# A change to a kernel

A Trainium2 kernel in raw Bass. Each change is traced through the code before it is run; then its result is given, and at the end why.

## The inputs

From the reference program:

~~~python
kernel_name = 'mk_gnn_resnorm_d2_gnn_r32_6052f0'
~~~

The reference program's inputs, by name, type and shape:

~~~text
x: float32 [3125, 128]
src: int32 [103125]
dst: int32 [103125]
edge_attr_20: float32 [103125, 20]
edge_weight: float32 [103125]
L0_gnn_W_in: float32 [128, 128]
L0_gnn_b_in: float32 [128]
L0_gnn_Wf1: float32 [20, 128]
L0_gnn_bf1: float32 [128]
L0_gnn_Wf2: float32 [128, 128]
L0_gnn_bf2: float32 [128]
L0_gnn_Wo1: float32 [128, 128]
L0_gnn_bo1: float32 [128]
L0_gnn_Wo2: float32 [128, 128]
L0_gnn_bo2: float32 [128]
L1_gnn_W1_w: float32 [128, 128]
L1_gnn_W1_b: float32 [128]
L1_gnn_W2_w: float32 [128, 128]
L1_gnn_W2_b: float32 [128]
L1_gnn_Watt_w: float32 [128, 128]
L1_gnn_Watt_b: float32 [128]
L1_gnn_a: float32 [256, 1]
~~~

## The kernel

This version passes the check below. Parts that the changes do not touch are left out, as marked.

~~~python
from contextlib import ExitStack
import concourse.bass as bass
from concourse import mybir
F32 = mybir.dt.float32
BF16 = mybir.dt.bfloat16
I32 = mybir.dt.int32
I16 = mybir.dt.int16
U8 = mybir.dt.uint8
ALU = mybir.AluOpType
ACT = mybir.ActivationFunctionType
AX = mybir.AxisListType.X
P = 128
N, D = 3125, 128
# ... lines 14 to 21 left out
E, RBF = 103125, 20
# ... lines 23 to 26 left out
HALF = 512
TQ = HALF // P
# ... lines 29 to 50 left out
GS = (0, 27, 54, 81, NG)
NS = len(GS) - 1
KS = (10, 10, 10, 8)
KM = max(KS)
SEG = [g * TG for g in GS]
TS = [SEG[s + 1] - SEG[s] for s in range(NS)]
TB = -(-NT // P)
OB = -(-NB // 4)
R2 = 32 + NB
RMAX = 24
LN2 = 0.6931471805599453
EPS = 1e-5
SLOPE = 0.2
LOW = -1e30
def build(nc, a, out):
    ctx = ExitStack()
    with ctx:
        def sb(name, shape, dt=F32):
            return ctx.enter_context(nc.sbuf_tensor(name, shape, dt))
        def sem(name):
            return ctx.enter_context(nc.semaphore(name))
        def sems(name, n):
            return [sem(f"{name}{k}") for k in range(n)]
        def dram(name, shape, dt=F32):
            return nc.dram_tensor(name, shape, dt).ap()
        table = [dram(f"edge_rows{s}", [(TS[s] + KS[s]) * P, RW]) for s in range(NS)]
        h_table = dram("h_table", [NP, 3 * D], BF16)
        h_rows = h_table.rearrange("n (k d) -> (n k) d", d=D)
        dst16 = dram("dst16", [EP], I16)
        cf_parts = dram("cf_parts", [3, TQ * D], BF16)
        passed = sem("passed")
        def stand_alone(eng):
            eng.sem_inc(passed, 1)
        ps_v = ctx.enter_context(nc.psum_tensor("ps_v", [P, 2, 512], F32))
        ps_wh = ctx.enter_context(nc.psum_tensor("ps_wh", [P, 2, 2, 512], F32))
        ps_d = ctx.enter_context(nc.psum_tensor("ps_d", [P, 2, 512], F32))
        ps_all = [ps_wh[:, k // 2, k % 2, :] for k in range(4)] + [ps_d[:, 0, :], ps_d[:, 1, :], ps_v[:, 0, :]]
        ps_v_flat = ps_v[:, :, :].rearrange("p a n -> p (a n)")
        ps_d_flat = ps_d[:, :, :].rearrange("p a n -> p (a n)")
        ident = sb("ident", [P, P])
        iota_i = sb("iota_i", [P, P], I32)
        iota_f = sb("iota_f", [P, P])
        pcol_i = sb("pcol_i", [P, 1], I32)
        pcol = sb("pcol", [P, 1])
        third = sb("third", [P, 1])
        pmod = sb("pmod", [P, 1])
        ones = sb("ones", [P, P])
        ones_row = sb("ones_row", [1, 512])
# ... lines 99 to 105 stand in the diff
        w1x = sb("w1x", [P, MR])
        w2 = sb("w2", [P, D])
        watt_t = sb("watt_t", [P, D])
        att2 = sb("att2", [P, 2])
        att_sum = sb("att_sum", [P, 1])
        batt = sb("batt", [P, 1])
        bo1 = sb("bo1", [P, 1])
        b_in = sb("b_in", [1, D])
        bf2 = sb("bf2", [1, D])
        bo2 = sb("bo2", [1, D])
        b1x = sb("b1x", [1, MR])
        b2 = sb("b2", [1, D])
        c2row = sb("c2row", [1, D])
        cf_row = sb("cf_row", [1, D])
        cf_left = sb("cf_left", [1, D])
        cf_split = sb("cf_split", [1, 3, TQ, D], BF16)
        cf3 = sb("cf3", [3, TQ * D], BF16)
        wa2b = sb("wa2b", [P, P])
        agg_t = sb("agg_t", [P, NP])
        edges = ctx.enter_context(ExitStack())
        def held(name, shape, dt=F32):
            return edges.enter_context(nc.sbuf_tensor(name, shape, dt))
        win_i = held("win_i", [P, NWIN], I32)
        win_off = held("win_off", [P, NWIN])
        src_col = held("src_col", [P, NT], I32)
        lo_f = held("lo_f", [P, NT])
        pos = held("pos", [P, NT], I32)
        bases = held("bases", [1, NS * NB], I32)
        bases_f = held("bases_f", [1, NS * NB])
        tot_row = held("tot_row", [1, NS * NB])
        tot_all = held("tot_all", [P, NS * NB])
        rounds = held("rounds", [1, 1], I32)
        slot = held("slot", [P, NS, KM])
        away = held("away", [P, NS, NB, KM])
        w_col = held("w_col", [P, NT])
        dst_lo = held("dst_lo", [NG, 1])
        dst_hi = held("dst_hi", [NG, 1])
        lo_row = held("lo_row", [1, NG])
        span = held("span", [1, NG])
        span_max = held("span_max", [1, 1])
        reached = held("reached", [1, NWIN])
        extra = held("extra", [1, 1])
        top = held("top", [1, 1])
        base_row = held("base_row", [1, NG])
        ctrl = held("ctrl", [1, NG + 1], I32)
        base_b = held("base_b", [P, NG])
        base_p = held("base_p", [P, NG])
        def window(first, w):
            start = nc.s_assert_within((first + w * WN) * 3, 0, (NP - WN) * 3, skip_runtime_bounds_check_because=(
                "base_row is at most NP - WN * (number of windows)"))
            return bass.ds(start, 3 * WN)
        def off_slots():
            for s in range(NS):
                ins = nc.vector.tensor_tensor(away[:, s, :, 0:KS[s]],
                                              slot[:, s, 0:KS[s]].unsqueeze(1).to_broadcast([P, NB, KS[s]]),
                                              tot_all[:, s * NB:(s + 1) * NB].unsqueeze(2).to_broadcast([P, NB, KS[s]]),
                                              ALU.is_ge)
            return ins
        def need(eng, s, count):
            if not isinstance(count, int) or count > 0:
                eng.wait_ge(s, count)
        def value(eng, ap, hi, lo=0):
            return eng.value_load(ap, min_val=lo, max_val=hi)
        with ExitStack() as prep:
            def tmp(name, shape, dt=F32):
                return prep.enter_context(nc.sbuf_tensor(name, shape, dt))
# ... lines 172 to 177 left out
            lo_in = tmp("lo_in", [NG, WG], I32)
            hi_in = tmp("hi_in", [NG, WG], I32)
            consts_in = sem("consts_in")
            edges_in = sem("edges_in")
            flats_in = sem("flats_in")
            x_in = sem("x_in")
            range_in = sem("range_in")
            range_fill = sem("range_fill")
            wrote = sem("wrote")
            cf_back = sem("cf_back")
            pool_made = sem("pool_made")
            zero_made = sem("zero_made")
            w1x_zero = sem("w1x_zero")
            flat_cast = sem("flat_cast")
            h_mm = sem("h_mm")
            h_hi = sem("h_hi")
            h_rest = sem("h_rest")
            h_mid = sem("h_mid")
            h_lo = sem("h_lo")
            small = sem("small")
            small_mm = sem("small_mm")
            cf_ready = sem("cf_ready")
            n_consts = 0
            block = prep.enter_context(nc.Block())
            row = lambda ap: ap.rearrange("(a n) -> a n", a=1)
            col = lambda ap: ap.rearrange("(n a) -> n a", a=1)
            dst_rows = a["dst_row"].rearrange("(g n) -> g n", g=NG)
            tail = E - (NG - 1) * WG
            @block.sync
            def _(sp):
                sp.dma_start(x_t[:], a["x_t"]).then_inc(x_in, 16)
                sp.dma_start(w_in[:], a["L0_gnn_W_in"]).then_inc(x_in, 16)
                sp.dma_start(b_in[:], row(a["L0_gnn_b_in"])).then_inc(x_in, 16)
                sp.dma_start(flat_dst[:], a["dst_row"].rearrange("(p t) -> p t", p=P)).then_inc(flats_in, 16)
                sp.wait_ge(range_fill, 2)
                for t in (lo_in, hi_in):
                    sp.dma_start(t[0:NG - 1, :], dst_rows[0:NG - 1, :]).then_inc(range_in, 16)
                    sp.dma_start(t[NG - 1:NG, 0:tail], dst_rows[NG - 1:NG, 0:tail]).then_inc(range_in, 16)
                sp.wait_ge(flat_cast, 1)
                sp.dma_start(dst16.rearrange("(p t) -> p t", p=P), flat_dst16[:]).then_inc(wrote, 16)
                sp.wait_ge(zero_made, 1)
                for s in range(NS):
                    sp.dma_start(table[s][TS[s] * P:(TS[s] + KS[s]) * P, :].rearrange("(p r) d -> p (r d)", p=P),
                                 zero[:, 0:KS[s] * RW]).then_inc(wrote, 16)
                sp.wait_ge(cf_ready, 3)
                sp.dma_start(cf_parts, cf_split[:, :, :, :].rearrange("a k c d -> a k (c d)")).then_inc(cf_back, 16)
                sp.wait_ge(cf_back, 16)
                sp.dma_start(cf3[:], cf_parts).then_inc(cf_back, 16)
                sp.wait_ge(h_lo, NC)
                sp.dma_start(h_table.rearrange("(b p) f -> p b f", p=P), h3[:, :, :]).then_inc(wrote, 16)
# ... lines 228 to 234 stand in the diff
                (watt_t[:], a["watt_t"]), (batt[:], col(a["L1_gnn_Watt_b"])), (att2[:], a["att2"]),
                (w2[:], a["L1_gnn_W2_w"]), (b2[:], row(a["L1_gnn_W2_b"])),
            ]
            n_consts = len(CONST_LOADS) + 2
            @block.scalar
            def _(act):
                for dst, src in CONST_LOADS:
                    act.dma_start(dst, src).then_inc(consts_in, 16)
                for dst, src in ((src_col, "src_col"), (w_col, "w_col")):
                    act.dma_start(dst[:, 0:NT], a[src]).then_inc(edges_in, 16)
                act.wait_ge(w1x_zero, 2)
                act.dma_start(w1x[:, 0:D], a["L1_gnn_W1_w"]).then_inc(consts_in, 16)
                act.dma_start(b1x[:, 0:D], row(a["L1_gnn_W1_b"])).then_inc(consts_in, 16)
                for c in range(NC):
                    act.wait_ge(h_mm, c + 1)
                    nc.scalar.activation(h3[:, c * CB:(c + 1) * CB, 0:D],
                                         ps_v_flat[:, 0:CN].rearrange("p (b d) -> p b d", d=D),
                                         ACT.Copy).then_inc(h_hi, 1)
                    act.wait_ge(h_rest, c + 1)
                    nc.scalar.activation(h3[:, c * CB:(c + 1) * CB, D:2 * D], h_left[:, :, :],
                                         ACT.Copy).then_inc(h_mid, 1)
            @block.gpsimd
            def _(pool):
                nc.gpsimd.memset(ident[:], 0.0).then_inc(pool_made, 1)
                pool.wait_ge(pool_made, 1)
                nc.gpsimd.affine_select(out=ident[:], in_=ident[:], compare_op=ALU.not_equal, fill=1.0, base=0,
                                        pattern=[[-1, P]], channel_multiplier=1).then_inc(pool_made, 1)
                nc.gpsimd.iota(iota_i[:], [[1, P]], base=0, channel_multiplier=0).then_inc(pool_made, 1)
                nc.gpsimd.iota(pcol_i[:], [[1, 1]], base=0, channel_multiplier=1).then_inc(pool_made, 1)
                nc.gpsimd.iota(win_i[:], [[WN, NWIN]], base=0, channel_multiplier=0).then_inc(pool_made, 1)
                nc.gpsimd.memset(zero[:], 0.0).then_inc(zero_made, 1)
            @block.tensor
            def _(pe):
                pe.wait_ge(x_in, 48)
                pe.wait_ge(small, 1)
                for c in range(NC):
                    if c:
                        need(pe, h_rest, c)
                    for b in range(CB):
                        o = ps_v_flat[:, b * P:(b + 1) * P]
                        k = (c * CB + b) * P
                        nc.tensor.matmul(o, x_t[:, k:k + P], w_in[:], start=True, stop=False)
                        mm = nc.tensor.matmul(o, ones_row[:, 0:P], b_in[:], start=False, stop=True)
                    mm.then_inc(h_mm, 1)
                pe.wait_ge(consts_in, 16 * n_consts)
                pe.wait_ge(small, 3)
                pe.wait_ge(pool_made, 5)
                s = ps_wh[:, 0, 0, :]
                nc.tensor.matmul(s[0:1, 0:D], neg_ln2[:], wf2[:], start=True, stop=False)
                nc.tensor.matmul(s[0:1, 0:D], ones_row[:, 0:1], bf2[:], start=False, stop=True)
                nc.tensor.matmul(s[0:1, D:2 * D], neg_ln2[:], wo2[:], start=True, stop=False)
                nc.tensor.matmul(s[0:1, D:2 * D], ones_row[:, 0:1], bo2[:], start=False, stop=True)
                nc.tensor.matmul(s[:, 256:258], watt_t[:], att2[:], start=True, stop=True)
                nc.tensor.matmul(s[0:1, 260:261], batt[:], att_sum[:], start=True, stop=True).then_inc(small_mm, 1)
                pe.wait_ge(small, 5)
                r = ps_wh[:, 0, 1, :]
                nc.tensor.matmul(r[0:1, 0:NG], dst_lo[:], ident[0:NG, 0:NG], start=True, stop=True)
                nc.tensor.matmul(r[0:1, P:P + NG], dst_hi[:], ident[0:NG, 0:NG], start=True,
                                 stop=True).then_inc(small_mm, 1)
                pe.wait_ge(small, 15)
                nc.tensor.matmul(r[:, 256:256 + NG], ones_row[:, 0:P], base_row[:], start=True,
                                 stop=True).then_inc(small_mm, 1)
            @block.vector
            def _(dve):
                done = [0]
                def link(ins):
                    done[0] += 1
                    ins.then_inc(small, 1)
                    dve.wait_ge(small, done[0])
                link(nc.vector.memset(ones_row[:], 1.0))
                nc.vector.memset(lo_in[:], N - 1).then_inc(range_fill, 1)
                nc.vector.memset(hi_in[:], 0).then_inc(range_fill, 1)
                nc.vector.memset(w1x[:], 0.0).then_inc(w1x_zero, 1)
                nc.vector.memset(b1x[:], 0.0).then_inc(w1x_zero, 1)
                nc.vector.memset(ones[:], 1.0)
                nc.vector.memset(ones3[:], 1.0)
                link(nc.vector.memset(neg_ln2[:], -LN2))
                dve.wait_ge(flats_in, 16)
                nc.vector.tensor_copy(flat_dst16[:], flat_dst[:]).then_inc(flat_cast, 1)
                dve.wait_ge(consts_in, 16 * n_consts)
                link(nc.vector.tensor_tensor(att_sum[:], att2[:, 0:1], att2[:, 1:2], ALU.add))
                for c in range(NC):
                    dve.wait_ge(h_hi, c + 1)
                    if c:
                        need(dve, h_mid, c)
                        need(dve, h_lo, c)
                    nc.vector.tensor_tensor(h_left[:, :, :], ps_v_flat[:, 0:CN].rearrange("p (b d) -> p b d", d=D),
                                            h3[:, c * CB:(c + 1) * CB, 0:D], ALU.subtract).then_inc(h_rest, 1)
                    dve.wait_ge(h_mid, c + 1)
                    dve.wait_ge(h_rest, c + 1)
                    nc.vector.tensor_tensor(h3[:, c * CB:(c + 1) * CB, 2 * D:3 * D], h_left[:, :, :],
                                            h3[:, c * CB:(c + 1) * CB, D:2 * D], ALU.subtract).then_inc(h_lo, 1)
                dve.wait_ge(range_in, 64)
                link(nc.vector.tensor_reduce(dst_lo[:], lo_in[:], AX, ALU.min))
                link(nc.vector.tensor_reduce(dst_hi[:], hi_in[:], AX, ALU.max))
                dve.wait_ge(pool_made, 5)
                nc.vector.tensor_copy(iota_f[:], iota_i[:])
                nc.vector.tensor_copy(win_off[:], win_i[:])
                link(nc.vector.tensor_copy(pcol[:], pcol_i[:]))
                link(nc.vector.tensor_scalar(third[:], pcol[:], 1.0 / 3, -1.0 / 3, ALU.mult, ALU.add))
                dve.wait_ge(small_mm, 2)
                r = ps_wh[:, 0, 1, :]
                link(nc.vector.tensor_copy(lo_row[:], r[0:1, 0:NG]))
                link(nc.vector.tensor_tensor(span[:], r[0:1, P:P + NG], lo_row[:], ALU.subtract))
                link(nc.vector.tensor_reduce(span_max[:], span[:], AX, ALU.max))
                link(nc.vector.tensor_scalar(reached[:, 1:NWIN], win_off[0:1, 1:NWIN], span_max[:, 0:1], None, ALU.is_le))
                link(nc.vector.tensor_reduce(extra[:], reached[:, 1:NWIN], AX, ALU.add))
                link(nc.vector.tensor_scalar(top[:], extra[:], -float(WN), float(NP - WN), ALU.mult, ALU.add))
                nc.vector.tensor_scalar(ctrl[:, NG:NG + 1], extra[:], 1.0, None, ALU.add)
                link(nc.vector.tensor_scalar(base_row[:], lo_row[:], top[:, 0:1], None, ALU.min))
                assert done[0] == 14
                link(nc.vector.tensor_copy(ctrl[:, 0:NG], base_row[:]))
                dve.wait_ge(small_mm, 3)
                nc.vector.tensor_scalar(pmod[:], third[:], ROUND, -ROUND, ALU.add, ALU.add)
                link(nc.vector.tensor_copy(base_b[:], r[:, 256:256 + NG]))
                nc.vector.tensor_scalar(base_p[:], base_b[:], pmod[:, 0:1], None, ALU.add)
                dve.wait_ge(edges_in, 32)
                s = ps_wh[:, 0, 0, :]
                nc.vector.tensor_copy(w1x[:, MR - 1:MR], s[:, 256:257])
                nc.vector.tensor_copy(b1x[:, D:D + 1], ones_row[:, 0:1])
                nc.vector.tensor_copy(b1x[:, MR - 1:MR], s[0:1, 260:261])
                nc.vector.tensor_scalar(wa2b[:], ones[:], s[:, 257:258], None, ALU.mult)
# ... lines 357 to 359 left out
                for k in range(3):
                    for dup in range(TQ):
# ... lines 362 to 367 left out
        with ExitStack() as rank:
            def tmp(name, shape, dt=F32):
                return rank.enter_context(nc.sbuf_tensor(name, shape, dt))
# ... lines 371 to 427 left out
            def _(dve):
# ... lines 429 to 447 left out
                counts_in = ps_v[:, 0, 0:TB * 64].rearrange("p (b w) -> p b w", w=64)
# ... lines 449 to 456 left out
                for s in range(NS):
                    t = slice(SEG[s], SEG[s + 1])
# ... lines 459 to 462 left out
                link(nc.vector.tensor_copy(seg_base[:], ps_v[0:R2, 1, 0:NS]))
                assert done[0] == 8
                for s in range(NS):
                    t = slice(SEG[s], SEG[s + 1])
# ... lines 467 to 476 left out
                nc.vector.tensor_copy(bases_f[:], ps_v[0:1, 0, 0:NS * NB])
                nc.vector.tensor_copy(bases[:], ps_v[0:1, 0, 0:NS * NB])
                link(nc.vector.tensor_copy(tot_row[:], ps_v[0:1, 0, 256:256 + NS * NB]))
# ... lines 480 to 489 left out
                link(nc.vector.tensor_copy(tot_all[:], ps_v[:, 1, 256:256 + NS * NB]))
# ... lines 491 to 507 left out
            @block.tensor
            def _(pe):
                pe.wait_ge(made, 12)
                pe.wait_ge(rk, 3)
                for b in range(TB):
                    t0, n = span_of(b)
                    for w in range(NB):
                        mm = nc.tensor.matmul(ps_v[0:n, 0, b * 64 + w:b * 64 + w + 1], win1[:, w, t0:t0 + n], ones_col[:],
                                              start=True, stop=True)
                mm.then_inc(rank_mm, 1)
                pe.wait_ge(rk, 5)
                for b in range(TB):
                    t0, n = span_of(b)
                    mm = nc.tensor.matmul(ps_d_flat[0:R2, t0:t0 + n], tile_n[0:n, b, :], ident[0:n, 0:n], start=True,
                                          stop=True)
                mm.then_inc(rank_mm, 1)
                pe.wait_ge(rk, 7)
                tri25 = before_w[:, :, :].rearrange("p a b -> p (a b)")[:, 0:R2]
                for s in range(NS):
                    mm = nc.tensor.matmul(ps_v[0:R2, 1, s:s + 1], tri25, run_n[0:NB, SEG[s + 1] - 1:SEG[s + 1]],
                                          start=True, stop=True)
                mm.then_inc(rank_mm, 1)
                pe.wait_ge(rk, 8)
                for s in range(NS):
                    nc.tensor.matmul(ps_v[0:1, 0, s * NB:(s + 1) * NB], seg_base[0:NB, s:s + 1], ident[0:NB, 0:NB],
                                     start=True, stop=True)
                    mm = nc.tensor.matmul(ps_v[0:1, 0, 256 + s * NB:256 + (s + 1) * NB],
                                          run_n[0:NB, SEG[s + 1] - 1:SEG[s + 1]], ident[0:NB, 0:NB], start=True, stop=True)
                mm.then_inc(rank_mm, 1)
                pe.wait_ge(rk, 13)
                nc.tensor.matmul(ps_v[:, 1, 256:256 + NS * NB], ones_row[:, 0:P], tot_row[:], start=True,
                                 stop=True).then_inc(rank_mm, 1)
                pe.wait_ge(rk, 18)
                for b in range(TB):
                    t0, n = span_of(b)
                    for k in range(OB):
                        w0, nw = k * 4, min(4, NB - k * 4)
                        if b:
                            pe.wait_ge(own_done, (b - 1) * OB + k + 1)
                        nc.tensor.matmul(own_bank(k)[:, 0:nw * n], tri_bf[:], win1[:, w0:w0 + nw, t0:t0 + n], start=True,
                                         stop=False, skip_group_check=True)
                        for w in range(w0, w0 + nw):
                            mm = nc.tensor.matmul(own_bank(k)[:, (w - w0) * n:(w - w0 + 1) * n], sel_w[:, w, :],
                                                  first_2[:, t0:t0 + n], start=False, stop=True, skip_group_check=True)
                        mm.then_inc(own_mm, 1)
# ... lines 553 to 559 stand in the diff
            sp_abs = tmp("sp_abs", [P, HALF])
            sp_exp = tmp("sp_exp", [P, HALF])
            sp_log = tmp("sp_log", [P, 2, HALF])
            filt = tmp("filt", [P, 2, HALF])
            h_edge = tmp("h_edge", [P, 2, TQ, D])
            x_rows = tmp("x_rows", [P, 2, TQ, RW])
            pos_now = tmp("pos_now", [P, 2, TQ], I32)
            back = tmp("back", [P, 2, KM, RW])
            back_lo = tmp("back_lo", [P, 2, KM])
            back_one = tmp("back_one", [P, KM, P])
            tail_one = tmp("tail_one", [P, 2, KM, P])
            f_in = sems("f_in", 2)
            dst_in = sems("dst_in", 2)
            win_in = sems("win_in", 2)
            f_ones = sem("f_ones")
            v_done = sems("v_done", 2)
            abs_done = sem("abs_done")
            exp_done = sem("exp_done")
            log_done = sems("log_done", 2)
            filt_done = sems("filt_done", 2)
            onehot_done = sems("onehot_done", 2)
            win_used = sems("win_used", 2)
            wh_done = sems("wh_done", 2)
            h_copied = sems("h_copied", 2)
            x_done = sems("x_done", 2)
            x_tile = sem("x_tile")
            added = [sems(f"added{j}_", TQ) for j in range(2)]
            back_in = sems("back_in", 2)
            back_off = sem("back_off")
            one_a = sem("one_a")
            one_b = sem("one_b")
            sum_a = sem("sum_a")
            sum_b = sem("sum_b")
            out_a = sem("out_a")
            out_b = sem("out_b")
            t_off = sem("t_off")
            t_one = sem("t_one")
            t_mm = sem("t_mm")
            t_out = sem("t_out")
            m_set = sem("m_set")
            m_in = sem("m_in")
            m_off = sem("m_off")
            m_one = sem("m_one")
            m_mm = sem("m_mm")
            m_out = sem("m_out")
            BACK_N = [0] + [min(NB, GS[s + 1] - GS[s] - 2) for s in range(1, NS)]
            STEADY = sum(BACK_N)
            TAIL = [(s, w) for s in range(NS) for w in range(NB) if s == NS - 1 or w >= BACK_N[s + 1]]
            def half_a(s):
                return KS[s] // 2
            def walk(eng, step):
                for s in range(NS):
                    lo, hi = GS[s], GS[s + 1]
                    if s == 0:
                        step(0, None, None, False)
                        step(1, None, None, False)
                        with eng.Fori(2, hi) as i:
                            step(i, None, None, False)
                        continue
                    g0, n = sum(BACK_N[:s]), BACK_N[s]
                    def at(w, p=0):
                        g = g0 + w
                        return s - 1, p * 2 + w, p * 2 + g, p + g // 2, g % 2
                    step(lo, None, None, False)
                    step(lo + 1, at(0), None, False)
                    with eng.Fori(0, (n - 1) // 2) as p:
                        for u in range(2):
                            step(p * 2 + (lo + 2 + u), at(1 + u, p), at(u, p), False)
                    if n % 2 == 0:
                        step(lo + n, at(n - 1), at(n - 2), False)
                    for i in range(lo + n + 1, hi):
                        step(i, None, at(n - 1) if i == lo + n + 1 else None, i == NG - 1)
            def base_of(eng, s, w):
                at = w + s * NB
                return value(eng, bases[0:1, bass.ds(at, 1)], TS[s] * P)
            block = conv.enter_context(nc.Block())
            @block.sync
# ... lines 637 to 643 stand in the diff
                        sp.wait_ge(sum_b, g - 1)
                        stand_alone(sp)
                    sp.dma_start(back[:, u, 0:KS[s], :],
                                 table[s][bass.ds(base, KS[s] * P), :].rearrange("(k p) d -> p k d", p=P)
                                 ).then_inc(back_in[u], 16)
                def half(i, j, last):
                    at = bass.ds((i * 2 + j) * HALF, HALF)
                    need(sp, onehot_done[j], i * n_win if not isinstance(i, int) or i else 0)
                    stand_alone(sp)
                    sp.dma_start(dst_bc[0:3 * WN, j, :], dst16[at].partition_broadcast(3 * WN)).then_inc(dst_in[j], 16)
                    first = value(sp, ctrl[0:1, bass.ds(i, 1)], NP - WN)
                    with sp.Fori(0, n_win) as w:
                        sp.wait_ge(win_used[j], i * n_win + w + 1)
                        sp.dma_start(h_win[:, j, :], h_rows[window(first, w), :]).then_inc(win_in[j], 16)
                    if not last:
                        sp.wait_ge(v_done[j], i + 1)
                        stand_alone(sp)
                        load_f(i + 1, j)
                def step(i, new, old, last):
                    if new is not None:
                        s, w = new[0:2]
                        if isinstance(w, int) and w == 0:
                            for j in range(2):
                                for q in range(TQ):
                                    sp.wait_ge(added[j][q], GS[s + 1] * 16)
                        load_back(*new)
                    half(i, 0, last)
                    half(i, 1, last)
                sp.wait_ge(f_ones, 1)
                load_f(0, 0)
                load_f(0, 1)
                walk(sp, step)
                sp.wait_ge(sum_b, STEADY)
                for j in range(2):
                    for q in range(TQ):
                        sp.wait_ge(added[j][q], NG * 16)
                for n, (s, w) in enumerate(TAIL):
                    base = base_of(sp, s, w)
                    if n >= 2:
                        sp.wait_ge(t_mm, n - 1)
                    sp.dma_start(back[:, n % 2, 0:KS[s], :],
                                 table[s][bass.ds(base, KS[s] * P), :].rearrange("(k p) d -> p k d", p=P)
                                 ).then_inc(back_in[n % 2], 16)
                n_round = value(sp, rounds[0:1, 0:1], RMAX + 1, 1)
                with sp.If(n_round > 1):
                    sp.wait_ge(t_out, len(TAIL))
                    with sp.Fori(1, n_round) as r:
                        sp.wait_ge(m_set, r * 2)
                        stand_alone(sp)
                        for s in range(NS):
                            with sp.Fori(0, NB) as w:
                                base = base_of(sp, s, w)
                                n = r * (NS * NB) + w + (s * NB - NS * NB)
                                sp.dma_start(back[:, 0, 0:KS[s], :],
                                             table[s][bass.ds(base, KS[s] * P), :].rearrange("(k p) d -> p k d", p=P)
                                             ).then_inc(m_in, 16)
                                sp.wait_ge(m_out, n + 1)
                                stand_alone(sp)
            @block.tensor
# ... lines 703 to 711 stand in the diff
                                              h_win[:, j, :], start=first_window and q == 0, stop=False,
                                              skip_group_check=True)
                    mm.then_inc(win_used[j], 1)
                def filter_and_h(i, j):
                    need(pe, x_done[j], i)
                    need(pe, h_copied[j], i)
                    nc.tensor.matmul(ps_wh[:, j, 0, :], ones3[:], cf3[:], start=True, stop=False, skip_group_check=True)
                    pe.wait_ge(win_in[j], i * n_win * 16 + 16)
                    pe.wait_ge(onehot_done[j], i * n_win + 1)
                    gather(i, j, True)
                    with pe.If(n_win > 1):
                        with pe.Fori(1, n_win) as w:
                            pe.wait_ge(win_in[j], (i * n_win + w + 1) * 16)
                            pe.wait_ge(onehot_done[j], i * n_win + w + 1)
                            gather(i, j, False)
                    pe.wait_ge(filt_done[j], i + 1)
                    for q in range(TQ):
                        mm = nc.tensor.matmul(ps_wh[:, j, 0, q * D:(q + 1) * D], filt[:, j, q * P:(q + 1) * P], wf2[:],
                                              start=False, stop=True, skip_group_check=True)
                    mm.then_inc(wh_done[j], 1)
                def sums(g, u, k0, k1, acc, ready, free, done):
                    pe.wait_ge(ready, g + 1)
                    need(pe, free, g)
                    for k in range(k0, k1):
                        mm = nc.tensor.matmul(acc, back[:, u, k, 0:D], back_one[:, k, :], start=k == k0, stop=k == k1 - 1)
                    mm.then_inc(done, 1)
                def step(i, new, old, last):
                    filter_and_h(i, 0)
                    if not last:
                        hidden(i + 1, 0)
                    if old is not None:
                        s, w, g, gh, u = old
                        sums(g, u, half_a(s), KS[s], ps_d[:, 1, 0:P], one_b, out_b, sum_b)
                    filter_and_h(i, 1)
                    if not last:
                        hidden(i + 1, 1)
                    if new is not None:
                        s, w, g, gh, u = new
                        sums(g, u, 0, half_a(s), ps_d[:, 0, 0:P], one_a, out_a, sum_a)
                for j in range(2):
                    pe.sem_inc(win_used[j], 1)
                hidden(0, 0)
                hidden(0, 1)
                walk(pe, step)
# ... lines 756 to 776 left out
            def _(act):
                def softplus(i, j):
                    n = i * 2 + j + 1
                    act.wait_ge(v_done[j], i + 1)
                    nc.scalar.activation(sp_abs[:], ps_v[:, j, :], ACT.Abs).then_inc(abs_done, 1)
# ... lines 782 to 801 left out
            def _(dve):
                n_win = value(dve, ctrl[0:1, NG:NG + 1], NWIN, 1)
                def onehots(i, j):
                    dve.wait_ge(dst_in[j], (i + 1) * 16)
                    stand_alone(dve)
                    with dve.Fori(0, n_win) as w:
                        dve.wait_ge(win_used[j], i * n_win + w + 1)
                        nc.vector.tensor_scalar(onehot_t[:, j, :], dst_bc[0:3 * WN, j, :], base_p[0:3 * WN, bass.ds(i, 1)],
                                                win_off[0:3 * WN, bass.ds(w, 1)], ALU.subtract,
                                                ALU.is_equal).then_inc(onehot_done[j], 1)
                def filters(i, j):
                    dve.wait_ge(log_done[j], i + 1)
                    need(dve, wh_done[j], i)
                    nc.vector.scalar_tensor_tensor(filt[:, j, :], ps_v[:, j, :], 0.0, sp_log[:, j, :], ALU.max,
                                                   ALU.add).then_inc(filt_done[j], 1)
                def products(i, j):
                    t = i * TG + j * TQ
                    for q in range(TQ):
                        need(dve, added[j][q], i * 16)
                    nc.vector.tensor_copy(pos_now[:, j, :], pos[:, bass.ds(t, TQ)])
                    nc.vector.tensor_copy(x_rows[:, j, :, D:RW], lo_f[:, bass.ds(t, TQ)].rearrange("p (q a) -> p q a", a=1))
                    dve.wait_ge(h_copied[j], i + 1)
                    for q in range(TQ):
                        ins = nc.vector.scalar_tensor_tensor(x_rows[:, j, q, 0:D], ps_wh[:, j, 0, q * D:(q + 1) * D],
                                                             w_col[:, bass.ds(t + q, 1)], h_edge[:, j, q, :], ALU.mult,
                                                             ALU.mult)
                        if q < TQ - 1:
# ... lines 829 to 836 left out
                def back_start(s, w, g, gh, u):
                    dve.wait_ge(back_in[u], gh * 16 + 16)
                    nc.vector.scalar_tensor_tensor(back_lo[:, u, 0:KS[s]],
                                                   away[:, s, bass.ds(w, 1), 0:KS[s]].rearrange("p a k -> p (a k)"),
# ... lines 841 to 843 left out
                def into(w, g, acc, ready, done):
                    dve.wait_ge(ready, g + 1)
                    o = agg_t[:, bass.ds(w * P, P)]
# ... lines 847 to 866 left out
                nc.vector.memset(f_t[:, :, :], 1.0).then_inc(f_ones, 1)
# ... lines 868 to 897 left out
                with dve.If(n_round > 1):
                    dve.wait_ge(t_out, len(TAIL))
                    with dve.Fori(1, n_round) as r:
# ... lines 901 to 910 left out
                        for s in range(NS):
                            with dve.Fori(0, NB) as w:
                                n = r * (NS * NB) + w + (s * NB - NS * NB)
                                dve.wait_ge(m_in, n * 16 + 16)
                                nc.vector.scalar_tensor_tensor(
                                    back_lo[:, 0, 0:KS[s]],
                                    away[:, s, bass.ds(w, 1), 0:KS[s]].rearrange("p a k -> p (a k)"), 1000.0,
# ... lines 918 to 924 left out
                                o = agg_t[:, bass.ds(w * P, P)]
                                nc.vector.tensor_tensor(o, ps_d[:, 0, 0:P], o, ALU.add).then_inc(m_out, 1)
            @block.gpsimd
            def _(pool):
                def step(i, s):
                    for j in range(2):
                        for q in range(TQ):
                            n = (i * 2 + j) * (TQ - 1) + q + 1
                            if q < TQ - 1:
# ... lines 934 to 937 left out
                            pool.indirect_dma_start(table[s], bass.IndirectOffsetOnAxis(
# ... lines 939 to 943 left out
                for j in range(2):
                    for q in range(TQ):
# ... lines 946 to 962 left out
        def carry(name, shape, dt=F32):
            return cnt.enter_context(nc.sbuf_tensor(name, shape, dt))
# ... lines 965 to 972 left out
        with ExitStack() as ranges:
            def tmp(name, shape, dt=F32):
                return ranges.enter_context(nc.sbuf_tensor(name, shape, dt))
# ... lines 976 to 1027 left out
            def _(dve):
# ... lines 1029 to 1063 left out
                nc.vector.tensor_copy(high_row[:, 0:512], ps_v[0:1, 0, :])
                nc.vector.tensor_copy(high_row[:, 512:SC * P], ps_v[0:1, 1, 0:SC * P - 512])
# ... lines 1066 to 1080 left out
                for b, n in ((0, NK // 2 + 1), (1, NK // 2)):
                    s = b * (NK // 2 + 1)
                    for k in range(KT):
                        nc.vector.tensor_scalar(tile_of[:, s:s + n, k], ps_v[:, b, 0:n], float(k), None, ALU.add)
                    ins = nc.vector.tensor_tensor(spans[:, s:s + n], upto[:, s:s + n], ps_v[:, b, 0:n], ALU.subtract)
# ... lines 1086 to 1092 left out
            def _(pe):
# ... lines 1094 to 1109 left out
                for b, n in ((0, NK // 2 + 1), (1, NK // 2)):
                    s = b * (NK // 2 + 1)
                    for c in range(SC):
                        nc.tensor.matmul(ps_v[:, b, 0:n], ones_bf[:], under[:, 0, c, s:s + n], start=c == 0,
# ... lines 1114 to 1124 left out
        with ExitStack() as count:
            def tmp(name, shape, dt=F32):
                return count.enter_context(nc.sbuf_tensor(name, shape, dt))
# ... lines 1128 to 1156 left out
            def lo_bank(k):
                return (ps_v if k < 2 else ps_d)[:, k % 2, :]
            def count_bank(g):
                return (ps_v if g % 4 < 2 else ps_d)[:, g % 2, 0:GB * KW]
# ... lines 1161 to 1164 left out
            def pairs(pe, done):
                for k, (t0, t1) in enumerate(BANKS):
                    o = slice(t0 * TP, t1 * TP)
# ... lines 1168 to 1190 left out
            def one_hots(buf, pair):
                at = pair if isinstance(pair, slice) else bass.ds(pair, GP)
# ... lines 1193 to 1210 left out
            def _(sp):
# ... lines 1212 to 1217 left out
                with sp.If(n_pass > 1):
                    sp.wait_ge(c_mask, NB)
                    with sp.Fori(1, n_pass) as k:
                        sp.wait_ge(l_key, k * len(BANKS))
                        stand_alone(sp)
                        with sp.Fori(0, NB) as t:
                            at = k * NB + t
                            sp.dma_start(stage[:, 0:1, :, :], c_tab[bass.ds(t, 1)].rearrange("a p h n -> p a h n")).then_inc(l_in, 16)
                            sp.wait_ge(l_add, at * TGR + (1 - NB) * TGR)
                            sp.dma_start(c_tab[bass.ds(t, 1)].rearrange("a p h n -> p a h n"),
# ... lines 1228 to 1238 left out
            def _(dve):
# ... lines 1240 to 1248 left out
                for g in range(NB * TGR):
                    if g >= OR:
                        dve.wait_ge(c_mm, g - OR + 1)
                    one_hots(g % OR, slice(g * GP, (g + 1) * GP)).then_inc(oh_done, 1)
                n_pass = value(dve, passes[0:1, 0:1], MAXP + 1, 1)
                with dve.If(n_pass > 1):
# ... lines 1255 to 1257 left out
                    with dve.Fori(1, n_pass) as k:
# ... lines 1259 to 1271 left out
                        with dve.Fori(0, NB) as t:
# ... lines 1273 to 1281 left out
                            nc.vector.tensor_scalar(mask[:, :, bass.ds(t * Q, Q)], stage[:, 0, :, :], 1.0, 0.0, ALU.min,
# ... lines 1283 to 1335 left out
        def slots(flat, rows, width):
            return flat[0:rows, 0:CB * P].rearrange("p (b n) -> p b n", n=P)[:, :, 0:width]
        with ExitStack() as nodes:
            def tmp(name, shape, dt=F32):
                return nodes.enter_context(nc.sbuf_tensor(name, shape, dt))
# ... lines 1341 to 1468 left out
        with ExitStack() as peak:
            def tmp(name, shape, dt=F32):
                return peak.enter_context(nc.sbuf_tensor(name, shape, dt))
# ... lines 1472 to 1489 left out
            def _(dve):
# ... lines 1491 to 1510 left out
                link(nc.vector.tensor_reduce(all_max[:], ps_v[0:1, 0, 0:P], AX, ALU.max))
                dve.wait_ge(spread, 1)
                link(nc.vector.tensor_copy(top_e[:], ps_v[:, 1, 0:1]))
# ... lines 1514 to 1519 left out
            def _(pe):
                pe.wait_ge(gm, 5)
                nc.tensor.matmul(ps_v[0:1, 0, 0:P], cand_max[:], ident[:], start=True, stop=True).then_inc(turned, 1)
                pe.wait_ge(gm, 6)
                nc.tensor.matmul(ps_v[:, 1, 0:1], ones_row[:, 0:P], all_max[:], start=True, stop=True).then_inc(spread, 1)
        cnt.close()
        with ExitStack() as last:
            def tmp(name, shape, dt=F32):
                return last.enter_context(nc.sbuf_tensor(name, shape, dt))
# ... lines 1529 to 1675 left out
            def _(pe):
# ... lines 1677 to 1692 left out
                for n, (c, h) in enumerate(UNITS):
# ... lines 1694 to 1696 left out
                    for k in range(HG):
                        for b in range(CB):
                            mm = nc.tensor.matmul(num(c, b, D + 1), wgt[:, n % 3, b, k, :], msg_sb[:, h * HG + k, 0:D + 1],
                                                  start=h == 0 and k == 0 and b % 3 == 0, stop=h == HB - 1 and k == HG - 1,
                                                  skip_group_check=True)
# ... lines 1702 to 1708 left out
def kernel(**inputs):
# ... lines 1710 to 1719 left out
    tiles = lambda v: v.reshape(SC, P, P).transpose(1, 0, 2)
    arrays = {
        "x_rows": x, "x_t": x.T,
        "f_t": np.pad(get["edge_attr_20"].T, ((0, 0), (0, pad))),
# ... lines 1724 to 1729 left out
    for k in ("L0_gnn_W_in", "L0_gnn_b_in", "L0_gnn_Wf1", "L0_gnn_bf1", "L0_gnn_Wf2", "L0_gnn_bf2", "L0_gnn_Wo1",
# ... lines 1731 to 1740 left out
~~~

## The check

Each version is built for the chip and then run in the instruction-level simulator with its race detector on. The run must end, and the outputs must be finite and agree with the reference within bounds. A version can fail by a data race, a semaphore race, a deadlock, NaN or inf, wrong values, a read of memory that it has not written, or a refusal by the build. The simulator fills memory that was never written with NaN and refuses most reads of bytes that still belong to an earlier tile. The race detector takes semaphore waits and drains, with what follows from them, as order. Queue order serves between TensorE's matmuls and transposes, except in the row-tile case below; on another engine it does not order a compute instruction's write after an earlier compute instruction's read, whatever the distance. It also counts as data races, when nothing orders them, two engines on one PSUM bank and 32-partition quadrant, reads included; two matmuls from different row tiles of one tiling mode into one bank and quadrant; and two Pool instructions in which different Q7 cores both read or both write the same 16 partitions, the cores being counted from each operand's start partition. A wait on an engine's compute instruction covers its earlier compute instructions. Most reads of SBUF or PSUM bytes last written under another tensor's name are refused, padding included.

## Change 1, to the kernel above

~~~diff
--- before.py
+++ after.py
@@ -99,7 +99,7 @@
         ones3 = sb("ones3", [3, P], BF16)
         neg_ln2 = sb("neg_ln2", [P, 1])
         w_in = sb("w_in", [P, D])
-        wf1 = sb("wf1", [RBF + 1, D])
+        wf1 = sb("wf1", [P, D])
         wf2 = sb("wf2", [P, D])
         wo1 = sb("wo1", [P, D])
         wo2 = sb("wo2", [P, D])
@@ -228,7 +228,9 @@
                 sp.wait_ge(cf_back, 32)
                 sp.wait_ge(wrote, 16 * (NS + 2))
             CONST_LOADS = [
-                (wf1[0:RBF, :], a["L0_gnn_Wf1"]), (wf1[RBF:RBF + 1, :], row(a["L0_gnn_bf1"])),
+                *[load for q in range(TQ) for load in (
+                    (wf1[q * 32:q * 32 + RBF, :], a["L0_gnn_Wf1"]),
+                    (wf1[q * 32 + RBF:q * 32 + RBF + 1, :], row(a["L0_gnn_bf1"])))],
                 (wf2[:], a["L0_gnn_Wf2"]), (bf2[:], row(a["L0_gnn_bf2"])),
                 (wo1[:], a["L0_gnn_Wo1"]), (bo1[:], col(a["L0_gnn_bo1"])),
                 (wo2[:], a["L0_gnn_Wo2"]), (bo2[:], row(a["L0_gnn_bo2"])),
@@ -553,7 +555,7 @@
         with ExitStack() as conv:
             def tmp(name, shape, dt=F32):
                 return conv.enter_context(nc.sbuf_tensor(name, shape, dt))
-            f_t = tmp("f_t", [RBF + 1, 2, HALF])
+            f_t = tmp("f_t", [P, 2, P])
             dst_bc = tmp("dst_bc", [P, 2, HALF], I16)
             h_win = tmp("h_win", [3 * WN, 2, D], BF16)
             onehot_t = tmp("onehot_t", [3 * WN, 2, HALF], BF16)
@@ -637,7 +639,9 @@
             def _(sp):
                 n_win = value(sp, ctrl[0:1, NG:NG + 1], NWIN, 1)
                 def load_f(i, j):
-                    sp.dma_start(f_t[0:RBF, j, :], a["f_t"][:, bass.ds((i * 2 + j) * HALF, HALF)]).then_inc(f_in[j], 16)
+                    for q in range(TQ):
+                        sp.dma_start(f_t[q * 32:q * 32 + RBF, j, :],
+                                     a["f_t"][:, bass.ds((i * 2 + j) * HALF + q * P, P)]).then_inc(f_in[j], 16)
                 def load_back(s, w, g, gh, u):
                     base = base_of(sp, s, w)
                     if not isinstance(g, int) or g >= 2:
@@ -703,9 +707,13 @@
             def _(pe):
                 n_win = value(pe, ctrl[0:1, NG:NG + 1], NWIN, 1)
                 def hidden(i, j):
-                    pe.wait_ge(f_in[j], (i + 1) * 16)
+                    pe.wait_ge(f_in[j], (i + 1) * (TQ * 16))
                     need(pe, filt_done[j], i)
-                    nc.tensor.matmul(ps_v[:, j, :], wf1[:], f_t[:, j, :], start=True, stop=True).then_inc(v_done[j], 1)
+                    for q in range(TQ):
+                        rows = slice(q * 32, q * 32 + RBF + 1)
+                        mm = nc.tensor.matmul(ps_v[:, j, q * P:(q + 1) * P], wf1[rows, :], f_t[rows, j, :], start=True,
+                                              stop=True, skip_group_check=True)
+                    mm.then_inc(v_done[j], 1)
                 def gather(i, j, first_window):
                     for q in range(TQ):
                         mm = nc.tensor.matmul(ps_wh[:, j, 1, q * D:(q + 1) * D], onehot_t[:, j, q * P:(q + 1) * P],
~~~

### Trace

1. The diff, hunk by hunk.
 - `wf1` grows from `[RBF + 1, D]` to `[P, D]`; it is SBUF.
 - `CONST_LOADS` replaces two `wf1` loads with eight: for q = 0..3, rows q*32..q*32+19 for the weights and row q*32+20 for the bias, on `consts_in`.
 - `f_t` changes from `[21, 2, 512]` to `[P, 2, P]`, still F32.
 - `load_f` issues four DMAs per half, into `f_t[q*32:q*32+20, j, :]`, each adding 16 to `f_in[j]`.
 - `hidden` waits for `(i + 1) * (TQ * 16)` and issues four matmuls in place of one. They read 21 rows at q*32 and write `ps_v[:, j, q*P:(q+1)*P]`. Only the last adds to `v_done[j]`.

2. Allocation and shapes. `TQ = HALF // P` = 4, so the groups start at 0, 32, 64 and 96, and the last ends at row 96+21 = 117, inside 128. `wf1` keeps 512 bytes per partition. `f_t` goes from 2*512*4 = 4096 bytes to 2*128*4 = 1024 bytes per partition. Space falls, so no sum is needed. The operand starts are the four row-group starts that the Trainium skill's TensorE page names for small-K matmuls. The operands `wf1[rows, :]` and `f_t[rows, j, :]` start on the same partition, with K = 21, M = 128 and N = 128.

3. Do the constant waits still match? `n_consts = len(CONST_LOADS) + 2` is computed from the list, so six more loads raise both sides by 96. The PE waits `consts_in >= 16 * n_consts` in prep, which covers all eight `wf1` writes before any `hidden`. The list is issued by `act`, and the two `w1x`/`b1x` loads still follow `act.wait_ge(w1x_zero, 2)`; that increment comes from DVE memsets that sit before the DVE's own constant wait. No cycle arises.

4. Who writes each byte read? For q = 3, rows 96..115 of `wf1` come from `L0_gnn_Wf1` and row 116 from `bf1`. Rows 117..127 are never written, but `rows = slice(96, 117)` leaves them out. For `f_t`, `nc.vector.memset(f_t[:, :, :], 1.0).then_inc(f_ones, 1)` fills every partition, and sync waits `f_ones >= 1` before `load_f(0, 0)`. Rows 20, 52, 84 and 116 therefore keep 1.0 for the bias, because DMAs write only 20 rows per group. No NaN enters.

5. Does the data agree? Group q loads edges from `(i*2 + j)*512 + q*128`, 128 of them. Its product lands in columns q*128..q*128+127 of the bank. For i=0, j=1, q=2 the source starts at 768, and the old matmul put edge 512+256 at column 256, the same place. For a middle trip i=50, j=0, q=3 the source starts at 51200+384, column 384. The values would be those of the old form.

6. Can `f_in` be met by different increments? The four DMAs for trip i raise `f_in[j]` from 64*i to 64*(i+1), and PE waits for the full 64*(i+1). The next four are issued only after `sp.wait_ge(v_done[j], i + 1)`, which PE signals after its wait passed. For i=0: 64; i=1: 128; the last trip i=NG-1: 64*NG, with no further load since `last` is true. The partial counts of DMAs in flight belong to one group that is waited for in full, so this is closed.

7. Is reuse of `f_t` and `ps_v` guarded? `mm.then_inc(v_done[j], 1)` is on q=3; the check says that a wait on an engine's compute instruction covers its earlier compute instructions. The refill of `f_t` after it is ordered. `need(pe, filt_done[j], i)` orders the four writes after DVE's read of `ps_v[:, j, :]`. ScalarE's Abs reads after `v_done[j] >= i+1`, which covers all four writes.

8. Do four `start=True` writes in one bank damage each other? Each clears the written bits of the whole 2 KiB bank but not the data. No group accumulates afterwards and the columns are disjoint, so the arithmetic survives if the writes are serial.

9. Are the four writes serial? `ps_v` is `[P, 2, 512]` F32, so `ps_v[:, j, :]` is exactly one 2 KiB bank. M = 128, so each matmul writes output partitions 0..127, all four quadrants of that bank. K = 21 fits one 32-row tile, and starts 0, 32, 64, 96 put the four in row tiles 0, 1, 2, 3 of one tiling mode. Between q=0 and q=1 there is no wait: the loop body is only `rows = ...` and `nc.tensor.matmul(...)`. The Trainium skill's PSUM page states that two TensorE writes from different row tiles of one tiling mode into one bank and quadrant raise the collision error, and that software must synchronise them. Queue order serves TensorE except exactly here. `skip_group_check=True` orders nothing. Disjoint columns do not help, since the rule is by bank and quadrant.

10. Could another line separate them? The waits on `f_in[j]` and `filt_done[j]` stand before the loop, and the increment stands after q=3. The first occurrence is `hidden(0, 0)`: q=0 into columns 0..127 and q=1 into columns 128..255 of bank j=0, partitions 0..127. The same repeats at `hidden(0, 1)` and every later trip. The old code had one matmul per call, in row tile 0, so the conflict is new.

11. Weighing. Loads, counts, initial bytes and values hold on the printed lines. The certain fault is the unordered pair of row-tile writes in one bank, reached at the start of the convolution block on every schedule and before any output. No earlier refusal shows in the operands. The forecast is a data race of the PSUM bank kind.

Verdict before the run: it fails with a data race (chance of passing: 4 in 100).

### Result

The version failed with a data race.

~~~text
PsumBankConflict: PSUM bank conflict (core 0): PE WRITE(ps_v) and the earlier PE WRITE(ps_v) both use PSUM bank 0, partitions 0-31, and nothing orders them: the earlier instruction is PE instruction #479 and engine PE is only synchronized with PE instructions through #478. PSUM collision: two Tensor Engine matmuls from different row tiles (stationary operands at SBUF partitions 0 and 32, tiling mode 32x128) write the same PSUM bank quadrant (partitions 0-127 and 0-127) without ordering. The PE array runs different row tiles of one tiling mode concurrently; on trn2 this is NRT error 1004 (PSUM_COLLISION) at 4 or more fp32 columns per matmul and silently wrong sums at 1-2 columns.
Prior Instruction I-3957 :  PE Matmult wait:S[f_in0]>=64 out=[dt.float32@ps_v_set:[[1024, 128], [1, 128]]] in=[dt.float32@f_t_set:[[256, 21], [1, 128]], dt.float32@wf1_set:[[128, 21], [1, 128]]] start_tensor_calc=True stop_tensor_calc=True tile_size=(32, 128) tile_position=(0, 0) 
Current Instruction I-3958 :  PE Matmult out=[dt.float32@ps_v_set+128:[[1024, 128], [1, 128]]] in=[dt.float32@f_t_set+8192:[[256, 21], [1, 128]], dt.float32@wf1_set+4096:[[128, 21], [1, 128]]] start_tensor_calc=True stop_tensor_calc=True tile_size=(32, 128) tile_position=(32, 0) 
~~~

## Trying a fix

Steps 9 and 10 found this: instructions I-3957 and I-3958 are q=0 and q=1 of `hidden(0, 0)`, row tiles 0 and 32, both in `ps_v` bank 0. All eight banks are taken, so this repair supplies a completion wait between consecutive matmuls.

~~~diff
--- before.py
+++ after.py
@@ -576,4 +576,5 @@
             f_ones = sem("f_ones")
             v_done = sems("v_done", 2)
+            v_part = sem("v_part")
             abs_done = sem("abs_done")
             exp_done = sem("exp_done")
@@ -711,4 +712,7 @@
                     need(pe, filt_done[j], i)
                     for q in range(TQ):
+                        if q:
+                            mm.then_inc(v_part, 1)
+                            pe.wait_ge(v_part, (i * 2 + j) * (TQ - 1) + q)
                         rows = slice(q * 32, q * 32 + RBF + 1)
                         mm = nc.tensor.matmul(ps_v[:, j, q * P:(q + 1) * P], wf1[rows, :], f_t[rows, j, :], start=True,
~~~

Each of q=1..3 now waits for its predecessor. Every call adds three to `v_part`, in the order (0,0), (0,1), (1,0), which matches `(i * 2 + j) * (TQ - 1) + q`. Each increment follows the wait for the previous one, and q=3 still signals `v_done[j]`. The next call's q=0 is ordered through `filt_done[j]`. The risks are one more semaphore, extra register arithmetic in PE loops, and a left-out use of `f_t`; all look small. Chance of passing: 88 in 100.

The patched version passed the check.

The pass confirms that a wait on `v_part` before each of q=1, 2 and 3 orders the writes that collided, and that its counts hold through all trips; the patched version was not run on a chip. The patch cures the fault, and its waits stand only between same-bank pairs, though each also covers PE's earlier instructions. The four row groups, their loads and the smaller `f_t` stay. It gives up any overlap of the four matmuls. The printed code shows no second place to mend.

## Why change 1 failed

The deciding rule is in the check, in the message and on the Trainium skill's PSUM page: TensorE queue order does not serve two writes from different row tiles of one tiling mode into one bank and quadrant. Before the change, `hidden` issued a single matmul, so no second row tile wrote that bank.

A chip would be harmed as well: the message gives error 1004 on trn2 at four or more fp32 columns per matmul, and these writes have 128. This kernel on a chip: not run.

The trace in hindsight. The forecast was right, and steps 9 and 10 decided it. The failing run settles the doubt of step 10, whether anything outside the loop orders the pair, but it stopped at the first `hidden` and tested neither the values of step 5 nor the `f_in` reuse of step 6. The patched version keeps both as the change wrote them, and its pass bears them out. It also bears out step 8, whose result depended on the writes being serial.

To carry over. When one matmul is split into several with operands at partitions 0, 32, 64 and 96, check that the row tiles write different PSUM banks or different 32-partition quadrants, or that a wait or drain separates them; disjoint columns and TensorE queue order do not suffice.
